# A change to a kernel

A Trainium2 kernel in raw Bass. Each change is traced through the code before it is run; then its result is given, and at the end why.

## The inputs

The reference program's inputs, by name, type and shape:

~~~text
x: float32 [12500, 128]
src: int32 [200000]
dst: int32 [200000]
edge_weight1: float32 [200000, 1]
L0_gnn_W1: float32 [256, 256]
L0_gnn_b1: float32 [256]
L0_gnn_W2: float32 [512, 128]
L0_gnn_b2: float32 [128]
L1_gnn_W_in: float32 [128, 128]
L1_gnn_b_in: float32 [128]
L1_gnn_Wq: float32 [2, 128, 128]
L1_gnn_bq: float32 [2, 128]
L1_gnn_Wk: float32 [2, 128, 128]
L1_gnn_bk: float32 [2, 128]
L1_gnn_Wv: float32 [2, 128, 128]
L1_gnn_bv: float32 [2, 128]
L1_gnn_We: float32 [2, 1, 128]
L1_gnn_Wskip: float32 [2, 128, 128]
L1_gnn_bskip: float32 [2, 128]
L1_gnn_Wbeta: float32 [2, 384, 1]
L1_gnn_bn_gamma: float32 [2, 128]
L1_gnn_bn_beta: float32 [2, 128]
~~~

## The kernel

This version passes the check below. Parts that the changes do not touch are left out, as marked.

~~~python
from contextlib import ExitStack, contextmanager
import concourse.bass as bass
from concourse import mybir
ALU = mybir.AluOpType
ACT = mybir.ActivationFunctionType
AX_X = mybir.AxisListType.X
F32 = mybir.dt.float32
I32 = mybir.dt.int32
P = 128
N = 12500
E = 200000
D = 128
# ... lines 13 to 20 left out
CH = 32
GR = 4
KG = CH // GR
STEPS = -(-(-(-E // P) + NB - 1) // (P)) * P
STEPS = STEPS if STEPS % (2 * CH) == 0 else STEPS + CH
NC_ = STEPS // CH
PAIRS = NC_ // 2
SJ = STEPS // P
HALVES = ((0, SJ // 2), (SJ // 2, SJ))
RW = 3 * P + 2
GB = 7
NG = NB // GB
GN = GB * P
# ... lines 34 to 36 left out
RING = 2 * CH
# ... lines 38 to 52 left out
        self.eng, self.sem, self.base, self.n = eng, sem, 0, 0
# ... lines 54 to 72 left out
def room(nc, phase):
    with ExitStack() as ctx:
        def sb(name, shape, dt=F32):
            return ctx.enter_context(nc.sbuf_tensor(f"{phase}_{name}", shape, dt))
        def psum(name, shape):
            return ctx.enter_context(nc.psum_tensor(f"{phase}_{name}", shape, F32))
        sems = []
        def sem(name):
            sems.append(nc.alloc_semaphore(f"{phase}_{name}"))
            return sems[-1]
        yield sb, psum, sem
# ... lines 84 to 89 left out
def declare(nc, t, ctx):
    def dram(name, shape, dt=F32):
        return nc.dram_tensor(name, shape, dt, kind="Internal").ap()
    def sb(name, shape, dt=F32):
        return ctx.enter_context(nc.sbuf_tensor(name, shape, dt))
    t.b_d = dram("block_of_step", [NC_, CH], I32)
    t.edge_d = dram("edge_records", [P, RK, STEPS])
    t.src_d = dram("source_records", [P, STEPS], I32)
    t.slot_d = dram("ring_place_of_step", [STEPS], I32)
    t.bank_d = dram("bank_of_step", [STEPS], I32)
    t.end_d = dram("step_groups_to_end_of_block", [NB], I32)
    t.need_d = dram("tile_groups_for_step", [STEPS], I32)
    t.top_d = dram("blocks_begun_at_step", [STEPS], I32)
# ... lines 103 to 109 stand in the diff
    t.r_d = dram("sage_own_part", [NP, D])
    t.u_d = dram("sage_own_hidden", [2, P, NP])
    t.g_d = dram("sage_hidden_transposed", [2, P, NP])
    t.z_d = dram("logits_and_x", [NP, D])
    t.hT_d = dram("conv_in_transposed", [P, NP])
    t.kv_d = dram("key_value", [NP, 2 * D])
# ... lines 116 to 122 left out
    t.ident = sb("identity", [P, P])
    t.minus = sb("minus_partition", [P, 1])
def declare_sums(nc, t, ctx):
    t.acc = ctx.enter_context(nc.sbuf_tensor("sums", [P, NB * AW], F32))
def setup_phase(nc, t, x, edge_rows, last_dst):
    with room(nc, "setup") as (sb, psum, sem):
# ... lines 129 to 164 left out
        rel = sb("rel", [P, SJ, P])
# ... lines 166 to 183 left out
        rows_in = [sem(f"rows_in{n}") for n in range(len(HALVES))]
        dst_ready, pen_step, rel_ready, pen_ready, srec_ready, turned, copied, tables_out, chain_v = (
            sem(k) for k in ("dst_ready", "pen_step", "rel_ready", "pen_ready", "srec_ready", "turned", "copied",
                             "tables_out", "chain_v"))
        by_row = "(j p) -> j p"
        with nc.Block() as block:
            @block.sync
            def _(sp):
                with nc.allow_non_contiguous_dma("small tables"):
                    sp.dma_start(lastd[:, :], last_dst.partition_broadcast(P)).then_inc(last_in, 16)
                    sp.dma_start(lastr[:, :], last_dst.rearrange(by_row, p=P)).then_inc(last_in, 16)
                    norm.sync(sp)
                    sp.wait_ge(rows_ready, 1)
                    for table, rows_i in ((t.slot_d, slot), (t.need_d, need), (t.last_d, lastuse), (t.bank_d, bank), (t.top_d, begun_i),
                                          (t.b_d.rearrange("c b -> (c b)"), bi)):
                        sp.dma_start(table.rearrange(by_row, p=P), rows_i[:, :]).then_inc(tables_out, 16)
# ... lines 200 to 209 stand in the diff
                        sp.dma_start(t.edge_d[:, :, P * lo:P * hi], erec[:, :, P * lo:P * hi]).then_inc(tables_out, 16)
                        sp.dma_start(t.src_d[:, P * lo:P * hi], srec_i[:, P * lo:P * hi]).then_inc(tables_out, 16)
# ... lines 212 to 218 stand in the diff
                pool.iota(part[:, :], [[0, 1]], 0, 1, allow_small_or_imprecise_dtypes=True).then_inc(iotas, 1)
                pool.iota(sval[:, :], [[P, SJ]], 0, 1, allow_small_or_imprecise_dtypes=True).then_inc(iotas, 1)
                pool.iota(svalm[:, :], [[P, SJ]], -1, 1, allow_small_or_imprecise_dtypes=True).then_inc(iotas, 1)
                pool.iota(first[:, :], [[P, SJ]], 1 - NB, 0, allow_small_or_imprecise_dtypes=True).then_inc(iotas, 1)
# ... lines 223 to 227 left out
                for n, (lo, hi) in enumerate(HALVES):
                    for j in range(lo, hi):
                        pool.indirect_dma_start(rec[:, j, :], None, edge_rows,
                                                bass.IndirectOffsetOnAxis(ap=ti[:, j:j + 1], axis=0)).then_inc(rows_in[n], 16)
                for n, (lo, hi) in enumerate(HALVES):
# ... lines 233 to 240 left out
            def _(dve):
# ... lines 242 to 259 left out
                dve.sem_inc(cols_ready, 1)
# ... lines 261 to 281 left out
                dve.sem_inc(rows_ready, 1)
# ... lines 283 to 287 left out
                def records(n):
# ... lines 289 to 293 left out
                    dve.sem_inc(dst_ready, 1)
# ... lines 295 to 300 left out
                    dve.sem_inc(rel_ready, 1)
# ... lines 302 to 331 left out
                dve.tensor_copy(srec[:, :, 4], rel[:, :, 0]).then_inc(srec_ready, 1)
                penalties(1)
            @block.tensor
            def _(pe):
                pe.wait_ge(cols_ready, 1)
                pe.transpose(psR[0:SJ, 0:P], tf[:, :], t.ident[:, :])
                pe.transpose(psR[0:SJ, P:2 * P], bf[:, :], t.ident[:, :]).then_inc(rows_turned, 1)
                for n, (lo, hi) in enumerate(HALVES):
                    pe.wait_ge(rel_ready, n + 1)
# ... lines 341 to 347 left out
            def _(act):
                def copies(n):
                    for j in range(*HALVES[n]):
# ... lines 351 to 353 left out
                        act.activation(srec_i[:, P * j:P * j + P], ps[:, j % 4, RK * P:4 * P], ACT.Copy).then_inc(copied, 1)
                act.sem_inc(norm.h_ready, 2)
# ... lines 356 to 379 left out
    last = NG // 2 - 1
# ... lines 381 to 387 left out
class Norm:
# ... lines 389 to 395 left out
    def moments(self, dve, chain, x, h):
# ... lines 397 to 399 left out
        dve.sem_inc(self.go_aggr, 1)
# ... lines 401 to 404 left out
    def coefficients(self, dve, chain, n, h):
# ... lines 406 to 408 left out
        dve.sem_inc(self.ln_ready, 1)
# ... lines 410 to 412 left out
    def apply(self, act, n, h, y, x):
        act.wait_ge(self.ln_ready, n + 1)
        for j in range(GB):
            last = act.activation(y[:, j, :], x[:, j, :], ACT.Relu, bias=self.shift[:, h, j:j + 1],
                                  scale=self.rstd[:, h, j:j + 1])
# ... lines 418 to 463 left out
class OwnHidden:
    def __init__(self, t, w1, b1, sb, psum, sem):
# ... lines 466 to 473 left out
        self.w_in, self.turned, self.copied, self.made, self.taken = (
            sem(f"own_{k}") for k in ("w_in", "turned", "copied", "made", "taken"))
        self.h_in, self.stored = ([sem(f"own_{k}{h}") for h in range(2)] for k in ("h_in", "stored"))
    def sync(self, sp):
        sp.dma_start(self.w1s[:, :], self.w1[0:P, :]).then_inc(self.w_in, 16)
        sp.dma_start(self.b1s[:, :], self.b1.rearrange("(c k) -> k c", k=P), allow_slow_non_contiguous=True).then_inc(self.w_in, 16)
    def vector(self, dve):
        pass
    def tensor(self, pe, turn):
        n, h, g = turn
        if isinstance(n, int) and n == 0:
            pe.wait_ge(self.w_in, 32)
        if not (isinstance(n, int) and n >= SPANS):
            pe.wait_ge(self.h_in[h], 16 * g + 16)
            if not (isinstance(n, int) and n == 0):
                pe.wait_ge(self.copied, n)
            pe.transpose(self.psT[:, 0:P], self.hb[:, h, 0, :], self.t.ident[:, :])
            pe.transpose(self.psT[:, P:SPAN], self.hb[:, h, 1, :], self.t.ident[:, :]).then_inc(self.turned, 1)
        if not (isinstance(n, int) and n == 0):
            pe.wait_ge(self.copied, n)
            if not (isinstance(n, int) and n == 1):
                pe.wait_ge(self.taken, 2 * n - 2)
            for c in range(2):
                last = pe.matmul(self.psH[:, c, :], self.w1s[:, P * c:P * c + P], self.hT[:, :], start=True, stop=True)
            last.then_inc(self.made, 1)
    def load(self, act, turn):
        n, h, g = turn
        act.dma_start(self.hb[:, h, :, :], block_rows(self.t.h_d)[:, bass.ds(n * 2, 2), :]).then_inc(self.h_in[h], 16)
    def scalar(self, act, turn):
        n, h, g = turn
        if isinstance(n, int) and n == 0:
            act.wait_ge(self.w_in, 32)
            self.load(act, (0, 0, 0))
            self.load(act, (1, 1, 0))
        if not (isinstance(n, int) and n >= SPANS):
            act.wait_ge(self.turned, n + 1)
            if not (isinstance(n, int) and n == 0):
                act.wait_ge(self.made, n)
            act.activation(self.hT[:, :], self.psT[:, 0:SPAN], ACT.Copy).then_inc(self.copied, 1)
            if not (isinstance(n, int) and n + 2 >= SPANS):
                self.load(act, (n + 2, h, g + 1))
        if not (isinstance(n, int) and n == 0):
            m, b, u = ahead(turn)
            act.wait_ge(self.made, m + 1)
            if not (isinstance(u, int) and u == 0):
                act.wait_ge(self.stored[b], 16 * u)
            for c in range(2):
                act.activation(self.out[:, b, c, :], self.psH[:, c, :], ACT.Identity,
                               bias=self.b1s[:, c:c + 1]).then_inc(self.taken, 1)
            act.wait_ge(self.taken, 2 * m + 2)
            act.dma_start(self.t.u_d.rearrange("c p n -> p c n")[:, :, bass.ds(m * SPAN, SPAN)],
# ... lines 525 to 528 left out
class OwnOutput:
    def __init__(self, t, w2, b2, sb, psum, sem):
# ... lines 531 to 537 left out
        self.w_in, self.ones_ready, self.made, self.taken = (sem(f"own_{k}") for k in ("w_in", "ones_ready", "made", "taken"))
        self.g_in, self.stored = ([sem(f"own_{k}{h}") for h in range(2)] for k in ("g_in", "stored"))
    def sync(self, sp):
        sp.dma_start(self.w2s[:, :, :], self.w2[0:HID, :].rearrange("(c k) o -> k c o", k=P)).then_inc(self.w_in, 16)
        sp.dma_start(self.b2s[:, :], self.b2.rearrange("(a d) -> a d", a=1)).then_inc(self.w_in, 16)
    def vector(self, dve):
        dve.memset(self.ones[:, :], 1.0).then_inc(self.ones_ready, 1)
    def tensor(self, pe, turn):
        n, h, g = turn
        if isinstance(n, int) and n == 0:
            pe.wait_ge(self.w_in, 32)
            pe.wait_ge(self.ones_ready, 1)
        if not (isinstance(n, int) and n >= SPANS):
            pe.wait_ge(self.g_in[h], 16 * g + 16)
            if not (isinstance(n, int) and n == 0):
                pe.wait_ge(self.taken, n)
            for j in range(2):
                at = self.ps[:, D * j:D * j + D]
                pe.matmul(at, self.ones[:, :], self.b2s[:, :], start=True, stop=False)
                for c in range(2):
                    last = pe.matmul(at, self.gb[:, h, c, P * j:P * j + P], self.w2s[:, c, :], start=False, stop=(c == 1))
            last.then_inc(self.made, 1)
    def load(self, act, turn):
        n, h, g = turn
        act.dma_start(self.gb[:, h, :, :], self.t.g_d.rearrange("c p n -> p c n")[:, :, bass.ds(n * SPAN, SPAN)]).then_inc(self.g_in[h], 16)
    def scalar(self, act, turn):
        n, h, g = turn
        if isinstance(n, int) and n == 0:
            self.load(act, (0, 0, 0))
            self.load(act, (1, 1, 0))
        if not (isinstance(n, int) and n >= SPANS):
            act.wait_ge(self.made, n + 1)
            if not (isinstance(g, int) and g == 0):
                act.wait_ge(self.stored[h], 16 * g)
            act.activation(self.out[:, h, :, :], self.ps[:, 0:2 * D].rearrange("p (j d) -> p j d", d=D), ACT.Copy).then_inc(self.taken, 1)
            if not (isinstance(n, int) and n + 2 >= SPANS):
                self.load(act, (n + 2, h, g + 1))
            act.wait_ge(self.taken, n + 1)
            act.dma_start(block_rows(self.t.r_d)[:, bass.ds(n * 2, 2), :], self.out[:, h, :, :]).then_inc(self.stored[h], 16)
# ... lines 577 to 579 left out
def sage_edges(nc, t, table, src_cols, tag, own, weight, bias, keeps):
    with room(nc, tag) as (sb, psum, sem):
        own = own(t, weight, bias, sb, psum, sem)
        msg = sb("msg", [P, RING * MW])
        sel = sb("sel", [P, RING, P])
        src = sb("src", [P, 2, SB], I32)
        rel = sb("rel", [P, STEPS]) if keeps else None
        slot = sb("slot", [1, STEPS], I32)
        bank = sb("bank", [1, STEPS], I32)
        need = sb("need", [1, STEPS // EARLY], I32)
# ... lines 590 to 595 stand in the diff
        ones_set, rel_in, slot_in, need_in, ends_in, last_in, go_p = (
            sem(k) for k in ("ones_set", "rel_in", "slot_in", "need_in", "ends_in", "last_in", "go_p"))
        src_in = [sem(f"src_in{b}") for b in range(2)]
        gathered = [sem(f"gathered{k}") for k in range(RG)]
        place_free, tiles_in, away_ready, sel_built, sel_ready, sums_ready, bank_free, chain_v = (
            sem(k) for k in ("place_free", "tiles_in", "away_ready", "sel_built", "sel_ready", "sums_ready", "bank_free", "chain_v"))
        with nc.Block() as block:
            @block.sync
            def _(sp):
                def load_src(b, n):
                    sp.dma_start(src[:, b, :], src_cols[:, bass.ds(n * SB, SB)]).then_inc(src_in[b], 16)
                def landed(k, half):
                    sp.wait_ge(gathered[k], 16 * GR * half + 16 * GR)
                    sp.sem_inc(tiles_in, 1)
                def half_lap(half, first):
                    for k in range(RG):
                        landed(k, half)
                        if k >= BEHIND or not first:
                            last = sp.value_load(lastuse[0:1, bass.ds(half * RG + (k - BEHIND), 1)],
                                                 min_val=1, max_val=STEPS // GR)
                            sp.wait_ge(sums_ready, last)
                            sp.sem_inc(place_free, 1)
                load_src(0, 0)
                load_src(1, 1)
                sp.sem_inc(place_free, RG)
                sp.dma_start(lastuse[:, :], t.last_d[0:TILES].rearrange("(a g e) -> a g e", a=1, e=GR)[:, :, GR - 1],
                             allow_slow_non_contiguous=True).then_inc(last_in, 16)
                if keeps:
                    sp.dma_start(rel[:, :], t.edge_d[:, 0, :]).then_inc(rel_in, 16)
# ... lines 625 to 647 left out
            def _(pool):
                def gather(b, k, n):
                    pool.wait_ge(place_free, n)
                    pool.sem_inc(go_p, 1)
                    for i in range(GR):
                        j = k * GR + i
                        pool.indirect_dma_start(
                            msg[:, j * MW:j * MW + D], None, table,
                            bass.IndirectOffsetOnAxis(ap=src[:, b, j:j + 1], axis=0)).then_inc(gathered[k], 16)
                for g in range(LAPS):
                    for b in range(2):
                        pool.wait_ge(src_in[b], 16 * g + 16)
                        for k in range(RG):
                            gather(b, k, g * (2 * RG) + (b * RG + k + 1))
                pool.wait_ge(src_in[0], 16 * LAPS + 16)
# ... lines 663 to 665 left out
            def _(act):
                def release(c, h, g, k):
# ... lines 668 to 673 left out
                    if keeps:
                        act.wait_ge(sel_built, KG * c + k + 1)
                    elif k % (KG // 2) == 0:
                        act.wait_ge(sel_in[h][k // (KG // 2)], 16 * g + 16)
                    act.sem_inc(sel_ready, 1)
                def build(c, h, g, k, used):
                    if used is not None:
                        act.wait_ge(sums_ready, KG * used + k + 1)
# ... lines 682 to 684 left out
                    for i in range(GR):
                        act.activation(sel[:, lo + i, :], t.iota[:, :], ACT.Abs,
                                       bias=rel[:, bass.ds(c * CH + (k * GR + i), 1)], scale=-1.0).then_inc(away_ready, 1)
                    act.wait_ge(away_ready, CH * c + (GR * k + GR))
                    act.activation(sel[:, lo:lo + GR, :], sel[:, lo:lo + GR, :], ACT.Relu, bias=1.0,
                                   scale=-1.0).then_inc(sel_built, 1)
                    if k == KG - 1:
# ... lines 692 to 697 stand in the diff
                        act.wait_ge(sums_ready, KG * used + (q + 1) * (KG // 2))
                    act.dma_start(sel[:, h * CH + q * half:h * CH + (q + 1) * half, :].rearrange("p s w -> p (s w)"),
                                  t.sel_d[bass.ds(c, 1), :, q * half * P:(q + 1) * half * P]
                                  .rearrange("a p w -> p (a w)")).then_inc(sel_in[h][q], 16)
                def following(c, h, g, k, used):
                    if keeps:
                        build(c, h, g, k, used)
                    elif k % (KG // 2) == KG // 2 - 1:
                        fetch(c, h, k // (KG // 2), used)
                def chunk(n, h, g, used):
# ... lines 708 to 713 stand in the diff
                    for h in range(2):
                        n = g * 2 + h
                        chunk(n, h, g, n - 1 if n > 0 else None)
                if keeps:
                    act.wait_ge(rel_in, 16)
                act.wait_ge(need_in, 32)
                for k in range(KG):
                    following(0, 0, 0, k, None)
                pair(0)
                for g in range(1, 2 * LAPS + 1):
                    pair(g)
                for n in range(4 * LAPS + 2, NC_ - 1):
# ... lines 726 to 734 stand in the diff
                chain = Chain(dve, chain_v)
                def flush(block, b):
                    end = dve.value_load(ends[0:1, bass.ds(block, 1)], min_val=1, max_val=STEPS // GR)
                    dve.wait_ge(sums_ready, end)
                    chain.link(dve.tensor_copy(t.acc[:, bass.ds(block * MW, MW)], ps[:, b * 512:b * 512 + MW]))
                    dve.memset(ps[:, b * 512:b * 512 + MW], 0.0).then_inc(bank_free, 1)
                own.vector(dve)
# ... lines 742 to 748 left out
            def _(pe):
                places = [pe.alloc_register(f"{tag}_slot{i}") for i in range(CH // 2)]
# ... lines 751 to 753 left out
                def loaded(regs, tab, at, top):
                    pe.load(regs, tab[0:1, bass.ds(at, len(regs))])
                    return [pe.snap(r, min_val=0, max_val=top) for r in regs]
                def chunk_sums(g, h):
                    c2 = g * 4 + 2 * h
                    for k in range(KG):
                        q = k // (KG // 2)
                        if k % (KG // 2) == 0:
                            at = loaded(places, slot, (c2 + q) * (CH // 2), RING - 1)
                            to = loaded(banks, bank, (c2 + q) * (CH // 2), SUM_BANKS - 1)
                        pe.wait_ge(sel_ready, g * (2 * KG) + (h * KG + k + 1))
                        for i in range(GR):
                            j = (k * GR + i) % (CH // 2)
# ... lines 767 to 772 stand in the diff
                        chunk_sums(g, h)
                for g in range(2 * LAPS + 1):
                    pair(g)
                for g in range(2 * LAPS + 1, PAIRS):
# ... lines 777 to 779 left out
def sage_dense(nc, t, w1, w2):
    with room(nc, "sage_dense") as (sb, psum, sem):
# ... lines 782 to 785 left out
        own = sb("own", [P, 2, 2, GN])
# ... lines 787 to 789 left out
        psT = psum("ps_turn", [P, 1024])
        psH = psum("ps_hid", [P, 2, 1024])
        psP = psum("ps_proj", [P, 1024])
        w_in, mean_ready, turned, copied, hid_made, both_ready, hid_ready, out_made, nbr_ready, inv_ready, chain_v = (
            sem(k) for k in ("w_in", "mean_ready", "turned", "copied", "hid_made", "both_ready", "hid_ready", "out_made",
# ... lines 795 to 798 left out
        with nc.Block() as block:
            @block.sync
            def _(sp):
                def load(n):
                    if n >= 2:
                        sp.wait_ge(both_ready, 2 * n - 2)
                    sp.dma_start(own[:, n % 2, :, :], nodes(t.u_d, n)).then_inc(own_in[n % 2], 16)
                sp.dma_start(w1s[:, :], w1[P:2 * P, :]).then_inc(w_in, 16)
                sp.dma_start(w2s[:, :, :], w2[HID:2 * HID, :].rearrange("(c k) o -> k c o", k=P)).then_inc(w_in, 16)
# ... lines 808 to 823 left out
            def _(dve):
# ... lines 825 to 834 left out
                def add_own(n):
                    dve.wait_ge(hid_made, n + 1)
                    dve.wait_ge(own_in[n % 2], 16 * (n // 2) + 16)
                    for c in range(2):
                        if n >= 1:
                            dve.wait_ge(hid_ready, 2 * n - 1 + c)
                        dve.tensor_tensor(both[:, c, :], psH[:, c, 0:GN], own[:, n % 2, c, :], ALU.add).then_inc(both_ready, 1)
# ... lines 842 to 848 left out
            def _(pe):
# ... lines 850 to 873 left out
                pe.wait_ge(w_in, 32)
# ... lines 875 to 883 left out
            def _(act):
                def copy(n):
# ... lines 886 to 888 left out
                    act.activation(aT[:, n % 2, :], psT[:, 0:GN], ACT.Copy).then_inc(copied, 1)
                def rectify(n):
# ... lines 891 to 893 left out
                    for c in range(2):
                        act.wait_ge(both_ready, 2 * n + c + 1)
                        act.activation(hid[:, n % 2, c, :], both[:, c, :], ACT.Relu).then_inc(hid_ready, 1)
                def take(n):
# ... lines 898 to 900 left out
                    act.activation(nbr[:, n % 2, :, :], psP[:, 0:GN].rearrange("p (j d) -> p j d", d=D), ACT.Copy).then_inc(nbr_ready, 1)
# ... lines 902 to 912 left out
def project_weights(sp, t, w_in, ws, bs, web, a, layer):
    for w, b, lo, name in ((t.wq, t.bq, 0, "q"), (ws, bs, 0, "k"), (ws, bs, D, "v")):
        sp.dma_start(w[:, lo:lo + D], a[f"L1_gnn_W{name}"][layer]).then_inc(w_in, 16)
        sp.dma_start(b[:, lo:lo + D], a[f"L1_gnn_b{name}"][layer].partition_broadcast(P)).then_inc(w_in, 16)
    sp.dma_start(web[:, :], a["L1_gnn_We"][layer].rearrange("a d -> (a d)").partition_broadcast(P)).then_inc(w_in, 16)
# ... lines 918 to 924 left out
def output_project(nc, t, a):
    with room(nc, "output") as (sb, psum, sem):
# ... lines 927 to 943 left out
        half = sb("half", [P, 2, GB])
# ... lines 945 to 951 left out
        w_in, w_ready, mean_ready, y_ready, down_ready, exp_done, tot_ready, lse_ready, z_ready, var_ready = (
            sem(k) for k in ("w_in", "w_ready", "mean_ready", "y_ready", "down_ready", "exp_done", "tot_ready", "lse_ready",
# ... lines 954 to 968 left out
        with nc.Block() as block:
            @block.sync
            def _(sp):
                def load(n):
                    if n >= 3:
                        sp.wait_ge(z_ready, n - 2)
                        sp.wait_ge(exp_done, n - 2)
                    sp.dma_start(y[:, n % 3, :, :], block_rows(t.r_d)[:, n * GB:(n + 1) * GB, :]).then_inc(r_in[n % 3], 16)
# ... lines 977 to 979 left out
                sp.dma_start(win[:, :], a["L1_gnn_W_in"]).then_inc(w_in, 16)
                sp.dma_start(bin_[:, :], a["L1_gnn_b_in"].rearrange("(k a) -> k a", a=1),
                             allow_slow_non_contiguous=True).then_inc(w_in, 16)
# ... lines 983 to 1030 left out
            def _(dve):
# ... lines 1032 to 1063 left out
                dve.wait_ge(w_in, 144)
# ... lines 1065 to 1080 left out
            def _(pe):
# ... lines 1082 to 1105 left out
                pe.wait_ge(w_in, 144)
# ... lines 1107 to 1119 left out
            def _(act):
# ... lines 1121 to 1130 left out
                def apply(n):
# ... lines 1132 to 1134 left out
                    for j in range(GB):
                        at = n * GB + j
                        last = act.activation(hn[:, n % 2, j, :], z_of(n)[:, j, :], ACT.Relu, bias=away[:, at:at + 1],
                                              scale=rstd[:, at:at + 1])
                    last.then_inc(hn_ready, 1)
                def copy(n):
# ... lines 1141 to 1143 left out
                    act.activation(hT[:, n % 2, :], psT[:, 0:GN], ACT.Copy).then_inc(copied, 1)
                def enter(n):
                    act.wait_ge(win_done, n + 1)
                    act.activation(res_of(n), psW[:, 0:GN], ACT.Relu, bias=bin_[:, 0:1]).then_inc(res_ready, 1)
                exponentials(0, 0, GB)
                act.wait_ge(w_in, 144)
# ... lines 1150 to 1162 left out
def chunk(g, half):
    return g * 2 + half, half, g
# ... lines 1165 to 1172 left out
SELG = 4
# ... lines 1174 to 1177 left out
LASTK = -(-(-(-E // P) + NB - 1 - (NC_ - 1) * CH) // GR)
LASTP = LASTK * GR // PAIR
LEAD = 3
assert NEAR < LASTK <= KG
assert HEADS * CH == P
def groups(a):
    c = a[0]
    return LASTK if isinstance(c, int) and c == NC_ - 1 else KG
def slots_of(a, b):
    if a is None:
        return [(None, 0, LASTP * PAIR, (0, LASTP))]
    last = groups(a) - 1
    slots = [(k, ADDS[k - NEAR], ADDS[k - NEAR + 1], PAIRS_OF[k - NEAR]) for k in range(NEAR, last)]
    return slots + [(last, ADDS[last - NEAR], CH, (PAIRS_OF[last - NEAR][0], KP))]
def conv_edges(nc, t, tag):
    with room(nc, tag) as (sb, psum, sem):
        HR = HEADS * CH
# ... lines 1195 to 1201 stand in the diff
        pen = sb("pen", [HR, 2, PW])
        stp = sb("stp", [P, 2, CH, HK])
        score = sb("score", [P, 2, HEADS, CH])
        qwe = sb("qwe", [P, HEADS, CH])
        fwd = sb("fwd", [HR, P])
# ... lines 1207 to 1221 left out
        psQ = psum("ps_query", [P, 4, 512])
        psC = psum("ps_sums", [P, BANKS, 512])
        psM = psum("ps_small", [P, 512])
        rows = psM[0:HR, 0:P]
        psFac = psM[:, 256:256 + HEADS]
# ... lines 1227 to 1242 stand in the diff
            sem(k) for k in ("below_ready", "expo_ready", "expo_turned", "pv_ready", "sums_ready", "ps_used"))
        def sums_of(h, step):
            w = (step % PAIR) * AW
            return psC[:, (KP * h + step // PAIR) % BANKS, w:w + AW]
# ... lines 1247 to 1249 left out
            n = min(OWN, NB - part * OWN)
            return psC[:, part % BANKS, 0:n * QW].rearrange("p (j w) -> p j w", w=QW), n
        def slots(h, k):
            return kv[:, h * CH + k * GR:h * CH + k * GR + GR, :]
# ... lines 1254 to 1265 stand in the diff
                        sp.wait_ge(scored, c + 1)
# ... lines 1267 to 1281 stand in the diff
                    c, h, g = a
                    pool.wait_ge(src_in[h], 16 * g + 16)
                    for k in range(groups(a)):
                        pool.wait_ge(sums_ready, KP * c + 2 * k + 2)
                        pool.sem_inc(go_p, 1)
                        for i in range(GR):
                            j = k * GR + i
                            pool.indirect_dma_start(
                                kv[:, h * CH + j, :], None, t.kv_d,
                                bass.IndirectOffsetOnAxis(ap=src[:, h, j:j + 1], axis=0)).then_inc(gathered[h * KG + k], 16)
                with pool.Fori(0, PAIRS - 1) as g:
                    for h in range(2):
                        gathers(chunk(g, h))
                for h in range(2):
                    gathers(chunk(PAIRS - 1, h))
            @block.vector
            def _(dve):
# ... lines 1299 to 1301 left out
                for s, n in ((scored, 2), (wd_used, 2), (blk_used, 2), (q_used, 2), (ps_used, 2)):
                    dve.sem_inc(s, n)
# ... lines 1304 to 1306 left out
                def multiply(a, k):
                    c, h, g = a
                    keys = slots(h, k)[:, :, 0:D].rearrange("p (b s) d -> p b s d", s=2)
                    dve.wait_ge(q_ready, KG * c + k + 1 + SELG)
                    dve.wait_ge(gathered[h * KG + k], 16 * GR * g + 16 * GR)
# ... lines 1312 to 1317 left out
                def edge_term(a, k):
                    c, h, g = a
                    if k == 0:
                        dve.wait_ge(wd_in[h], 96 * g + 96)
                    w = wd[:, h, 0, k * GR:k * GR + GR].rearrange("p (b s) -> p b s", s=2)
                    dve.tensor_tensor(qwe[:, :, k * GR:k * GR + GR].rearrange("p h (b s) -> p b s h", s=2),
                                      query(k)[:, :, :, D:QW], bc(w, 3, [P, 2, 2, HEADS]), ALU.mult).then_inc(q_used, 1)
# ... lines 1325 to 1334 left out
                def blocks_of(b, half):
                    c, h, g = b
                    if half == 0:
                        dve.wait_ge(blk_in[h], 16 * g + 16)
                        dve.sem_inc(go_v, 1)
                    dve.load(regs, blk[0:1, h, half * (CH // 2):(half + 1) * (CH // 2)])
                    if half == 1:
                        dve.sem_inc(blk_used, 1)
# ... lines 1343 to 1349 left out
                def softmax(b, fill):
# ... lines 1351 to 1353 left out
                    dve.wait_ge(q_used, KG * c + groups(b) + 2)
# ... lines 1355 to 1357 left out
                    dve.tensor_tensor(near, near, bc(wd[:, h, 1, :], 1, [P, HEADS, CH]), ALU.add).then_inc(scored, 1)
# ... lines 1359 to 1405 left out
                    dve.sem_inc(wd_used, 1)
# ... lines 1407 to 1460 left out
                stages(chunk(0, 1), chunk(0, 0))
                for g in range(PAIRS - 1):
                    stages(chunk(g + 1, 0), chunk(g, 1))
                    stages(chunk(g + 1, 1), chunk(g + 1, 0))
                stages(None, chunk(PAIRS - 1, 1))
            @block.tensor
            def _(pe):
                pe.sem_inc(q_ready, SELG)
                pe.sem_inc(sums_ready, 2 * KP)
# ... lines 1470 to 1472 left out
                def blocks_of(a, half):
                    c, h, g = a
                    if half == 0:
                        pe.wait_ge(blk_in[h], 16 * g + 16)
                        pe.sem_inc(go_t, 1)
                    pe.load(regs, blk[0:1, h, half * (CH // 2):(half + 1) * (CH // 2)])
# ... lines 1479 to 1485 stand in the diff
                                         t.qreg[:, bass.ds(at[(k * GR + i) % (CH // 2)] * QW, QW)], start=True, stop=True)
                    last.then_inc(q_ready, 1)
                def sums(b, lo, hi):
                    c, h, g = b
                    for j in range(lo, hi):
                        k = j // (GR // PAIR)
                        if j % (GR // PAIR) == 0:
                            pe.wait_ge(pv_ready, KG * c + k + 1)
                            if k % 2 == 0:
                                pe.wait_ge(sel_in[k // 2 % (SELG // 2)], 16 * ((KG * c + k) // SELG) + 16)
                        pe.wait_ge(ps_used, KP * c + j + (1 if h == 0 and j < 2 else 0))
                        for step in range(PAIR * j, PAIR * j + PAIR):
                            last = pe.matmul(sums_of(h, step), sel[:, k % SELG, step % GR, :],
                                             kv[:, h * CH + step, DEN:2 * D], start=True, stop=True)
                        last.then_inc(sums_ready, 1)
                def stages(a, b, following):
                    c, h, g = b
                    at = loaded()
                    pe.wait_ge(scored, c + 1 + 2)
                    pe.sem_inc(go_t, 1)
                    pe.transpose(rows, score[:, h, :, :].rearrange("p h t -> p (h t)"), t.ident[:, :]).then_inc(rows_ready, 1)
# ... lines 1507 to 1511 left out
                    pe.sem_inc(go_t, 1)
                    pe.transpose(psExp, expo[:, :], t.ident[0:HR, 0:HR])
                    pe.wait_ge(fac_ready, c + 1)
                    pe.sem_inc(go_t, 1)
# ... lines 1516 to 1534 left out
                at = blocks_of(chunk(0, 0), 0)
                pe.wait_ge(own_taken, FIRST_OWN)
                for k in range(KG):
                    if k == KG // 2:
                        at = blocks_of(chunk(0, 0), 1)
                    queries(chunk(0, 0), k, at)
                    make_queries(*OWN_PARTS[k])
                pe.wait_ge(own_taken, OWN_PARTS[-1][1])
                queries(chunk(0, 1), 0, blocks_of(chunk(0, 1), 0))
                stages(chunk(0, 1), chunk(0, 0), chunk(1, 0))
                for g in range(PAIRS - 2):
                    stages(chunk(g + 1, 0), chunk(g, 1), chunk(g + 1, 1))
                    stages(chunk(g + 1, 1), chunk(g + 1, 0), chunk(g + 2, 0))
                stages(chunk(PAIRS - 1, 0), chunk(PAIRS - 2, 1), chunk(PAIRS - 1, 1))
                stages(chunk(PAIRS - 1, 1), chunk(PAIRS - 1, 0), None)
# ... lines 1550 to 1556 stand in the diff
                    half = q % (SELG // 2)
                    act.wait_ge(sums_ready, KP * c + 2 * (2 * q + 1) + 2 + 2 * KP - 2 * SELG)
# ... lines 1559 to 1603 stand in the diff
                    stages(chunk(g + 1, 1), chunk(g + 1, 0), chunk(g + 2, 0))
                stages(chunk(PAIRS - 1, 0), chunk(PAIRS - 2, 1), chunk(PAIRS - 1, 1))
                stages(chunk(PAIRS - 1, 1), chunk(PAIRS - 1, 0), None)
                stages(None, chunk(PAIRS - 1, 1), None)
def conv_after(nc, t, layer, a, out):
    final = layer == LAYERS - 1
    with room(nc, f"after{layer}") as (sb, psum, sem):
# ... lines 1611 to 1638 left out
        w_in, p_in, w_ready, p_ready, front_ready, out_ready, skip_ready, xr_ready, turned, copied = (
            sem(k) for k in ("w_in", "p_in", "w_ready", "p_ready", "front_ready", "out_ready", "skip_ready", "xr_ready",
# ... lines 1641 to 1644 left out
        rel_ready, new_ready, proj_ready, qkv_ready, back_turned, lifted, res_ready, h_out, chain_v, chain_p = (
            sem(k) for k in ("rel_ready", "new_ready", "proj_ready", "qkv_ready", "back_turned", "lifted", "res_ready",
# ... lines 1647 to 1662 left out
        with nc.Block() as block:
            @block.sync
            def _(sp):
                def load(n):
                    sp.dma_start(hT[:, columns(n)], t.hT_d[:, columns(n)]).then_inc(h_in[n], 16)
                sp.dma_start(web[:, :], a["L1_gnn_We"][layer].rearrange("a d -> (a d)").partition_broadcast(P)).then_inc(w_in, 16)
                sp.dma_start(wskip[:, :], a["L1_gnn_Wskip"][layer]).then_inc(w_in, 16)
                sp.dma_start(wbeta[:, :], a["L1_gnn_Wbeta"][layer].rearrange("(k d) a -> d (k a)", k=3),
                             allow_slow_non_contiguous=True).then_inc(w_in, 16)
                sp.dma_start(bskip[:, :], a["L1_gnn_bskip"][layer].rearrange("(d a) -> d a", a=1),
                             allow_slow_non_contiguous=True).then_inc(w_in, 16)
                load(0)
                load(1)
                sp.dma_start(gamma[:, :], a["L1_gnn_bn_gamma"][layer].rearrange("(d a) -> d a", a=1)).then_inc(w_in, 16)
                sp.dma_start(beta[:, :], a["L1_gnn_bn_beta"][layer].rearrange("(d a) -> d a", a=1)).then_inc(w_in, 16)
# ... lines 1678 to 1700 left out
            def _(dve):
# ... lines 1702 to 1726 left out
                dve.wait_ge(w_in, 96)
# ... lines 1728 to 1748 left out
                def new(n):
                    dve.wait_ge(rel_ready, n + 1)
# ... lines 1751 to 1778 left out
            def _(pool):
# ... lines 1780 to 1791 left out
                pool.wait_ge(w_in, 96)
# ... lines 1793 to 1805 left out
            def _(pe):
# ... lines 1807 to 1848 left out
                pe.wait_ge(w_in, 96)
# ... lines 1850 to 1866 left out
            def _(act):
                def enter(n):
# ... lines 1869 to 1871 left out
                    act.activation(xrT[:, n % 3, :], psX, ACT.Identity, bias=bskip[:, 0:1]).then_inc(xr_ready, 1)
                def copy(n):
                    act.wait_ge(turned, n + 1)
                    act.activation(outT[:, n % 3, :], psO, ACT.Copy).then_inc(copied, 1)
# ... lines 1876 to 1880 left out
                def rectify(n):
                    if n >= 3:
                        act.wait_ge(new_ready, n - 2)
                    act.activation(xrT[:, n % 3, :], x_of(n), ACT.Relu, bias=shift[:, 0:1],
                                   scale=mul[:, 0:1]).then_inc(rel_ready, 1)
                act.wait_ge(w_in, 96)
# ... lines 1887 to 1952 left out
~~~

## The check

Each version is built for the chip and then run in the instruction-level simulator with its race detector on. The run must end, and the outputs must be finite and agree with the reference within bounds. A version can fail by a data race, a semaphore race, a deadlock, NaN or inf, wrong values, a read of memory that it has not written, or a refusal by the build. The simulator fills memory that was never written with NaN and refuses most reads of bytes that still belong to an earlier tile. The race detector takes semaphore waits and drains, with what follows from them, as order. Queue order serves between TensorE's matmuls and transposes, except in the row-tile case below; on another engine it does not order a compute instruction's write after an earlier compute instruction's read, whatever the distance. It also counts as data races, when nothing orders them, two engines on one PSUM bank and 32-partition quadrant, reads included; two matmuls from different row tiles of one tiling mode into one bank and quadrant; and two Pool instructions in which different Q7 cores both read or both write the same 16 partitions, the cores being counted from each operand's start partition. A wait on an engine's compute instruction covers its earlier compute instructions. Most reads of SBUF or PSUM bytes last written under another tensor's name are refused, padding included.

## Change 1, to the kernel above

~~~diff
--- before.py
+++ after.py
@@ -103,7 +103,7 @@
     t.last_d = dram("step_groups_to_last_use", [STEPS], I32)
     t.sel_d = dram("selections", [NC_, P, CH * P])
     t.step_d = dram("step_records", [STEPS, HK])
-    t.place_d = dram("place_rows", [NC_, CH * P])
+    t.selT_d = dram("selections_turned", [NC_, P, CH * P])
     t.pen_d = dram("run_penalties", [STEPS, PW])
     t.h_d = dram("sage_in", [NP, D])
     t.p_d = dram("sage_hidden_projected", [NP, D])
@@ -200,10 +200,7 @@
                     sp.wait_ge(ends_ready, 1)
                     sp.dma_start(t.end_d.rearrange("(p a) -> p a", a=1), endg[0:NB, :],
                                  allow_slow_non_contiguous=True).then_inc(tables_out, 16)
-                    places = t.place_d.rearrange("(j a) (b e) -> (a b) j e", a=P // CH, e=P)
                     for n, (lo, hi) in enumerate(HALVES):
-                        sp.wait_ge(rel_ready, n + 1)
-                        sp.dma_start(places[:, lo:hi, :], rel[:, lo:hi, :]).then_inc(tables_out, 16)
                         sp.wait_ge(pen_ready, n + 1)
                         sp.dma_start(t.pen_d.rearrange("(j p) w -> p j w", p=P)[:, lo:hi, :], pen[:, lo:hi, :]).then_inc(tables_out, 16)
                         sp.wait_ge(copied, hi)
@@ -212,7 +209,7 @@
                     sp.wait_ge(srec_ready, 1)
                     sp.dma_start(t.step_d.rearrange("(j p) w -> p j w", p=P), srec[:, :, :],
                                  allow_slow_non_contiguous=True).then_inc(tables_out, 16)
-                    sp.wait_ge(tables_out, 16 * (8 + 4 * len(HALVES)))
+                    sp.wait_ge(tables_out, 16 * (8 + 3 * len(HALVES)))
             @block.gpsimd
             def _(pool):
                 pool.iota(t.iota[:, :], [[1, P]], 0, 0, allow_small_or_imprecise_dtypes=True).then_inc(iotas, 1)
@@ -590,6 +587,10 @@
         newest = sb("newest", [1, STEPS // GR], I32)
         ends = sb("ends", [1, NB], I32)
         lastuse = sb("lastuse", [1, GROUPS], I32)
+        selT = sb("selT", [P, 2, GR * P]) if keeps else None
+        psS = psum("ps_sel", [P, 2, 512]) if keeps else None
+        sel_turned, selT_taken = sem("sel_turned"), sem("selT_taken")
+        selT_out = [sem(f"selT_out{b}") for b in range(2)]
         ps = psum("ps_sums", [P, SUM_BANKS * 512])
         sel_out = [sem(f"sel_out{h}") for h in range(2)]
         sel_in = [[sem(f"sel_in{h}{q}") for q in range(2)] for h in range(2)]
@@ -692,6 +693,14 @@
                         act.wait_ge(sel_built, KG * c + KG)
                         act.dma_start(t.sel_d[bass.ds(c, 1), :, :].rearrange("a p w -> p (a w)"),
                                       sel[:, h * CH:h * CH + CH, :].rearrange("p s w -> p (s w)")).then_inc(sel_out[h], 16)
+                def keep_turned(c, k):
+                    n = c * KG + k
+                    act.wait_ge(sel_turned, n + 1)
+                    if n >= 2:
+                        act.wait_ge(selT_out[n % 2], 16 * (n // 2))
+                    act.activation(selT[:, n % 2, :], psS[:, n % 2, :], ACT.Copy).then_inc(selT_taken, 1)
+                    act.wait_ge(selT_taken, n + 1)
+                    act.dma_start(t.selT_d[c, :, k * GR * P:(k + 1) * GR * P], selT[:, n % 2, :]).then_inc(selT_out[n % 2], 16)
                 def fetch(c, h, q, used):
                     half = CH // 2
                     if used is not None:
@@ -708,6 +717,8 @@
                     for k in range(KG):
                         release(n, h, g, k)
                         following(n + 1, 1 - h, g + h, k, used)
+                        if keeps and n + k > 0:
+                            keep_turned(*divmod(n * KG + k - 1, KG))
                         if k == OWN_AT and n <= SPANS:
                             own.scalar(act, (n, h, g))
                 def pair(g):
@@ -726,9 +737,13 @@
                     chunk(n, n % 2, n // 2, n - 1)
                 for k in range(KG):
                     release(NC_ - 1, 1, PAIRS - 1, k)
+                    if keeps:
+                        keep_turned(*divmod((NC_ - 1) * KG + k - 1, KG))
                 if keeps:
+                    keep_turned(NC_ - 1, KG - 1)
                     for h in range(2):
                         act.wait_ge(sel_out[h], 16 * PAIRS)
+                        act.wait_ge(selT_out[h], 16 * (NC_ * KG // 2))
                 own.finish(act)
             @block.vector
             def _(dve):
@@ -767,6 +782,13 @@
                             last = pe.matmul(ps[:, bass.ds(to[j] * 512, MW)], sel[:, h * CH + k * GR + i, :],
                                              msg[:, bass.ds(at[j] * MW, MW)], start=False, stop=False, skip_group_check=True)
                         last.then_inc(sums_ready, 1)
+                        if keeps:
+                            n = (g * 2 + h) * KG + k
+                            if n >= 2:
+                                pe.wait_ge(selT_taken, n - 1)
+                            for i in range(GR):
+                                last = pe.transpose(psS[:, n % 2, P * i:P * i + P], sel[:, h * CH + k * GR + i, :], t.ident[:, :])
+                            last.then_inc(sel_turned, 1)
                 def pair(g):
                     for h in range(2):
                         own.tensor(pe, (g * 2 + h, h, g))
@@ -1195,7 +1217,6 @@
         kv = sb("kv", [P, RING, 2 * D])
         sel = sb("sel", [P, SELG, GR, P])
         selT = sb("selT", [P, SELG, GR * P])
-        place = sb("place", [P, 2, 2 * GR * P])
         src = sb("src", [P, 2, CH], I32)
         wd = sb("wd", [P, 2, 2, CH])
         blk = sb("blk", [1, 2, CH], I32)
@@ -1227,16 +1248,14 @@
         edges_of_run = run[:, :].rearrange("p (s w) -> p s w", s=2)[:, :, 0:CH]
         heads = t.ident[:, ::CH]
         psExp = psM[:, 264:264 + HR]
-        wd_in, blk_in, src_in, place_in = (
-            [sem(f"{k}{h}") for h in range(2)] for k in ("wd_in", "blk_in", "src_in", "place_in"))
-        sel_in = [sem(f"sel_in{q}") for q in range(SELG // 2)]
+        wd_in, blk_in, src_in = (
+            [sem(f"{k}{h}") for h in range(2)] for k in ("wd_in", "blk_in", "src_in"))
+        sel_in, selT_in = ([sem(f"{k}{q}") for q in range(SELG // 2)] for k in ("sel_in", "selT_in"))
         gathered = [sem(f"gathered{k}") for k in range(2 * KG)]
         own_made, own_taken = sem("own_made"), sem("own_taken")
         go_v, go_p, go_t, chain_v = (sem(k) for k in ("go_v", "go_p", "go_t", "chain_v"))
-        scored, wd_used, rel_used, blk_used, away_ready = (
-            sem(k) for k in ("scored", "wd_used", "rel_used", "blk_used", "away_ready"))
-        sel_ready, selT_ready, awayT_ready, place_used, q_ready, q_used = (
-            sem(k) for k in ("sel_ready", "selT_ready", "awayT_ready", "place_used", "q_ready", "q_used"))
+        scored, wd_used, blk_used, q_ready, q_used = (
+            sem(k) for k in ("scored", "wd_used", "blk_used", "q_ready", "q_used"))
         rows_ready, drop_ready, fac_exp, fac_ready = (
             sem(k) for k in ("rows_ready", "drop_ready", "fac_exp", "fac_ready"))
         below_ready, expo_ready, expo_turned, pv_ready, sums_ready, ps_used = (
@@ -1254,12 +1273,7 @@
         with nc.Block() as block:
             @block.sync
             def _(sp):
-                flat = t.place_d.rearrange("c n -> (c n)")
                 steps = t.b_d.rearrange("c n -> (c n)")
-                def places(c, h, g, q):
-                    sp.wait_ge(place_used, 4 * c + q + 1)
-                    sp.dma_start(place[:, q % 2, :], flat[bass.ds(c * (CH * P) + q * (2 * GR * P), 2 * GR * P)]
-                                 .partition_broadcast(P)).then_inc(place_in[q % 2], 16)
                 for g in range(PAIRS):
                     for h in range(2):
                         c = g * 2 + h
@@ -1267,15 +1281,11 @@
                         sp.dma_start(src[:, h, :], t.src_d[:, bass.ds(c * CH, CH)]).then_inc(src_in[h], 16)
                         sp.wait_ge(wd_used, c + 1)
                         sp.dma_start(wd[:, h, :, :], t.edge_d[:, 1:3, bass.ds(c * CH, CH)]).then_inc(wd_in[h], 16)
-                        places(c, h, g, 0)
-                        places(c, h, g, 1)
                         sp.wait_ge(blk_used, c + 1)
                         sp.dma_start(blk[:, h, :], steps[bass.ds(c * CH, CH)].rearrange("(a n) -> a n", a=1)).then_inc(blk_in[h], 16)
                         for k in range(HEADS):
                             sp.dma_start(pen[CH * k:CH * k + CH, h, :], t.pen_d[bass.ds(c * CH, CH), :]).then_inc(wd_in[h], 16)
                         sp.dma_start(stp[:, h, :, :], t.step_d[bass.ds(c * CH, CH), :].partition_broadcast(P)).then_inc(wd_in[h], 16)
-                        places(c, h, g, 2)
-                        places(c, h, g, 3)
             @block.gpsimd
             def _(pool):
                 def gathers(a):
@@ -1479,7 +1489,9 @@
                     return loaded()
                 def queries(a, k, at):
                     c, h, g = a
-                    pe.wait_ge(selT_ready, KG * c + k + 1)
+                    pe.wait_ge(q_used, KG * c + k + 1)
+                    if k % 2 == 0:
+                        pe.wait_ge(selT_in[k // 2 % (SELG // 2)], 16 * ((KG * c + k) // SELG) + 16)
                     for i in range(GR):
                         last = pe.matmul(psQ[:, 2 * (k % 2) + i // 2, (i % 2) * QW:(i % 2) * QW + QW],
                                          selT[:, k % SELG, P * i:P * i + P],
@@ -1550,7 +1562,6 @@
                 stages(None, chunk(PAIRS - 1, 1), None)
             @block.scalar
             def _(act):
-                act.sem_inc(place_used, 2)
                 def select(b, q):
                     c, h, g = b
                     lo, hi = 2 * q, min(2 * q + 2, groups(b))
@@ -1559,45 +1570,34 @@
                     act.dma_start(sel[:, 2 * half:2 * half + hi - lo, :, :].rearrange("p k i w -> p (k i w)"),
                                   t.sel_d[bass.ds(c, 1), :, lo * GR * P:hi * GR * P]
                                   .rearrange("a p w -> p (a w)")).then_inc(sel_in[half], 16)
-                def select_turned(a, k):
+                def select_turned(a, q):
                     c, h, g = a
-                    q = k // 2
-                    if k % 2 == 0:
-                        act.wait_ge(place_in[q % 2], 32 * c + (16 * (q // 2) + 16))
-                    act.wait_ge(q_used, KG * c + k + 1)
-                    act.activation(selT[:, k % SELG, :], place[:, q % 2, (k % 2) * GR * P:(k % 2 + 1) * GR * P], ACT.Abs,
-                                   bias=t.minus[:, 0:1]).then_inc(awayT_ready, 1)
-                    act.wait_ge(awayT_ready, KG * c + k + 1)
-                    if k % 2 == 1:
-                        act.sem_inc(place_used, 1)
-                    act.activation(selT[:, k % SELG, :], selT[:, k % SELG, :], ACT.Relu, bias=1.0,
-                                   scale=-1.0).then_inc(selT_ready, 1)
+                    lo, hi = 2 * q, min(2 * q + 2, groups(a))
+                    half = q % (SELG // 2)
+                    act.wait_ge(q_ready, KG * c + 2 * q + SELG - 2)
+                    act.dma_start(selT[:, 2 * half:2 * half + hi - lo, :].rearrange("p k w -> p (k w)"),
+                                  t.selT_d[bass.ds(c, 1), :, lo * GR * P:hi * GR * P]
+                                  .rearrange("a p w -> p (a w)")).then_inc(selT_in[half], 16)
                 def stages(a, b, following):
                     c, h, g = b
                     select(b, 0)
                     select(b, 1)
                     if a is not None:
-                        select_turned(a, 2)
+                        select_turned(a, 1)
                     act.wait_ge(drop_ready, c + 1)
                     act.activation(fac[:, :], drop[:, :], ACT.Exp).then_inc(fac_exp, 1)
                     act.wait_ge(below_ready, c + 1)
                     act.activation(expo[:, :], below[:, :], ACT.Exp).then_inc(expo_ready, 1)
                     if a is not None:
-                        for k in range(3, 6):
-                            select_turned(a, k)
+                        select_turned(a, 2)
+                        select_turned(a, 3)
                     select(b, 2)
-                    if a is not None:
-                        select_turned(a, 6)
                     select(b, 3)
-                    if a is not None and groups(a) == KG:
-                        select_turned(a, 7)
                     if following is not None:
-                        for k in range(2):
-                            select_turned(following, k)
-                for k in range(KG):
-                    select_turned(chunk(0, 0), k)
-                for k in range(2):
-                    select_turned(chunk(0, 1), k)
+                        select_turned(following, 0)
+                for q in range(KG // 2):
+                    select_turned(chunk(0, 0), q)
+                select_turned(chunk(0, 1), 0)
                 stages(chunk(0, 1), chunk(0, 0), chunk(1, 0))
                 with act.Fori(0, PAIRS - 2) as g:
                     stages(chunk(g + 1, 0), chunk(g, 1), chunk(g + 1, 1))
~~~

### Trace

1. Hunks in order.
- `place_d` becomes `selT_d` [NC_, P, CH*P].
- Setup drops the two `places` stores and their `rel_ready` waits; the `tables_out` total becomes 8 + 3 per half.
- `sage_edges` gains `selT` (2 x 512 fp32), `psS` (two 2 KiB banks), `sel_turned`, `selT_taken`, `selT_out[2]`.
- ACT gains `keep_turned`, called one group late in `chunk`, in the tail, and once more at the end, plus final `selT_out` waits.
- PE gains four transposes after each group's sums.
- `conv_edges` loses `place` and its semaphores, gains `selT_in[2]`; sync loses the `places` loads.
- PE `queries` waits on `q_used` and `selT_in`.
- ACT `select_turned` becomes a DMA per pair of groups.

2. Sizes. ceil(200000/128) = 1563. With NB = 98 (from GB = 7, consistent with SPANS of two blocks), 1563 + 97 = 1660, rounded up to STEPS = 1664. So NC_ = 52, PAIRS = 26, SJ = 13, KG = 8, LASTK = 7.

3. Setup count. Stores per half are now `pen_d`, `edge_d`, `src_d`, which is three; two halves give six, against four each before. The sum 8 + 6 matches `16 * (8 + 3 * len(HALVES))`. Does removing sync's `rel_ready` wait expose a store? `pen` has `pen_ready`, and the records have `copied`; PE still waits on `rel_ready` itself. Nothing there needs the removed wait.

4. Layout of `selT_d`. The transpose puts sel[edge, slot] at psS[slot, P*i + edge], and the store places it at columns k*512 + i*128 + edge of row `slot`. The old `place` row was (step, edge) compared with the partition, so the content is the same 0/1 matrix. Four 128-column fp32 transposes fill exactly one 2 KiB bank, and nothing accumulates, so bits cleared by a later one do no harm; the Trainium skill's PSUM page says four transposes packed into one bank this way are fine.

5. Buffers of the turned path. PE for index n waits `selT_taken >= n - 1`: for n = 2 that is 1, meaning ACT has copied index 0 out of bank 0; for n = 415 it is 414, index 413. ACT reads bank n%2 only after `sel_turned >= n + 1`. ACT overwrites selT[n%2] after `selT_out[n % 2] >= 16 * (n // 2)`: n = 2 waits 16, n = 415 waits 16*207. The DMA follows `selT_taken >= n + 1`. Indices run 0..406 in chunks 0..50, 407..414 in the tail, 415 last: 416, or 208 per half, equal to `NC_ * KG // 2`. These counts agree.

6. Can ACT rebuild `sel` while a transpose still reads it? `build(n+1, ..., k, n-1)` waits on PE only through `sums_ready`, and the transposes come after that increment. But before chunk n's step k, ACT has already run `keep_turned` to index 8n+k-2, which waits `sel_turned >= 8n+k-1`. The old occupant is index 8(n-1)+k = 8n+k-8, which is covered. For n = 1, k = 0: index 0 is overwritten, and chunk 0's k = 7 waited index 6. No race.

7. Does the new ACT wait on PE close a cycle with `own`? ACT in chunk 0:
   - k = 0: `release`, `following`; `n + k > 0` is false, so no `keep_turned`. Then `if k == OWN_AT and n <= SPANS: own.scalar(...)`.
   - k = 1: `release`, `following`, then `keep_turned(0, 0)`, which does `act.wait_ge(sel_turned, 1)`. Only after it, in the same trip, comes the `OWN_AT` test.

   PE in `pair(0)`: `own.tensor(pe, (0, 0, 0))` comes before `chunk_sums(0, 0)`. `OwnHidden.tensor` with n = 0 does `pe.wait_ge(self.h_in[h], 16 * g + 16)`, that is h_in[0] >= 16. `OwnOutput.tensor` does the same on `g_in[0]`.

8. Who raises h_in[0]? Only `load`, and `load(act, (0, 0, 0))` is called only inside `scalar` at n = 0, on ACT. Its `sync` method loads only weights and bias. So unless `own.scalar` has run before k = 1's `keep_turned`, the ring is: ACT waits `sel_turned >= 1`; PE gives that after group 0's transposes; PE stands at `own.tensor` waiting for h_in[0]; the load stands behind ACT's own wait. It is closed for every OWN_AT from 1 to 7, including 1, because `keep_turned` precedes `own.scalar` in the trip. Only OWN_AT = 0 opens it.

9. Did the version before have that ring? In chunk 0 `used` is None, so `build` has no `sums_ready` wait and `release` waits on ACT's own `sel_built`, apart from the left-out lines 668 to 673. ACT could reach any OWN_AT without PE having passed group 0, so the old code allowed any value. The value of OWN_AT is on a left-out line. A named position in 0..KG-1, reached after PE has had time to turn the span, reads as a place inside the chunk, not its first trip; that is likelihood, not proof.

10. Later turns, for completeness. At chunk 1, k = 1, ACT waits index 8, so PE must pass `own.tensor` turn 1: h_in[1] was loaded in scalar turn 0, `copied >= 1` came from turn 0, and `taken >= 2n-2` is skipped at n = 1. In a middle chunk n, `copied >= n` and `taken >= 2n-2` come from scalar turn n-1, during chunk n-1. The ring exists only at the start.

11. Conv counts. `q_ready` starts at SELG = 4. `select_turned(a, q)` replaces groups 8c+2q-4 and 8c+2q-3; their completion makes q_ready 8c+2q-2+4 = 8c+2q+2, equal to `KG * c + 2 * q + SELG - 2`. PE waits `16 * ((8c+k)//4) + 16` on half k//2%2: k = 0 gives 16, k = 4 of chunk 0 gives 32, one DMA per half per four groups. In chunk 51, q = 3 fetches one group (6..7), and `queries` stops at group 6 if it follows `groups`, which the left-out PE lines decide. `q_used` starts at 2, so `8c+k+1` frees the psQ pair of group index minus 2, as ACT's wait did before.

12. Conv order on ACT. `select_turned(a, 2)` needs queries 0, 1 of a, and `select_turned(a, 3)` needs 2, 3; the old `select_turned(a, 5)` at the same place already needed `q_used >= 8c+6`, that is groups 0..3 consumed. No tighter dependence. `selT_d` is fully stored before the sage block ends by `act.wait_ge(selT_out[h], ...)`.

13. Space. `psS` needs two banks beside `SUM_BANKS` and the own buffers; SUM_BANKS is left out, so the total cannot be formed. SBUF grows by 4 KiB in the keeping phase and shrinks in conv.

14. Weighing. Data order, layout and counts close. The one place that does not close from the printed lines is chunk 0: `keep_turned(0, 0)` makes ACT wait for PE's first group ahead of the `own.scalar` that issues the load PE needs first. With any OWN_AT above 0 that stalls on every schedule. The forecast is a deadlock at the start of the keeping SAGE pass; the residual doubt is OWN_AT = 0, and, less, the PSUM total.

Verdict before the run: it deadlocks (chance of passing: 30 in 100).

### Result

The version deadlocked.

~~~text
DeadlockException: Deadlock detected!
simulate(): machine quiescent with 12 timeline(s) still parked — deadlock:
  Core 0: PE waits for ACT, ACT waits for PE.
  The program has branches, so an instruction said to be still to come may never run.
  Core 0: PE is stuck at I-25501 (Matmult, kernel.py:487): first_own_h_in0 (Sem105) is 0 and must be >= 16. ACT I-11652 (DMACopy, kernel.py:498) would add 16, but comes 17 instructions after I-11616, where ACT is stuck; 24 more instructions would add to it.
  Core 0: ACT is stuck at I-11616 (Activation, kernel.py:701): first_sel_turned (Sem109) is 0 and must be >= 1. PE I-25625 (Matmult, kernel.py:790) would add 1, but comes 19 instructions after I-25501, where PE is stuck; 415 more instructions would add to it.
  Core 0: SP is stuck at I-1101 (EventSemaphore, just before kernel.py:615): first_sums_ready (Sem149) is 0 and must be >= 1. PE I-25621 (Matmult, kernel.py:782) would add 1, but 
~~~

## Trying a fix

Steps 7 and 8 found this ring: PE at line 487 wants `first_own_h_in0` >= 16, while ACT at 701 wants `first_sel_turned` >= 1, 17 instructions before the load at 498. Issuing both first loads before `pair(0)` works for any OWN_AT.

~~~diff
--- before.py
+++ after.py
@@ -501,6 +501,4 @@
         if isinstance(n, int) and n == 0:
             act.wait_ge(self.w_in, 32)
-            self.load(act, (0, 0, 0))
-            self.load(act, (1, 1, 0))
         if not (isinstance(n, int) and n >= SPANS):
             act.wait_ge(self.turned, n + 1)
@@ -560,7 +558,4 @@
     def scalar(self, act, turn):
         n, h, g = turn
-        if isinstance(n, int) and n == 0:
-            self.load(act, (0, 0, 0))
-            self.load(act, (1, 1, 0))
         if not (isinstance(n, int) and n >= SPANS):
             act.wait_ge(self.made, n + 1)
@@ -731,4 +726,6 @@
                 for k in range(KG):
                     following(0, 0, 0, k, None)
+                own.load(act, (0, 0, 0))
+                own.load(act, (1, 1, 0))
                 pair(0)
                 for g in range(1, 2 * LAPS + 1):
~~~

PE can now finish own turn 0 and group 0 before ACT reaches `keep_turned(0, 0)`. Turn 1 needs only `copied` from turn 0, which stands in chunk 0. Each load still runs once, so the `h_in` and `g_in` counts stay as they were, and no space is added. Left are faults that the deadlock hid: the conv counts of `q_ready` and `selT_in`, and the alignment of `psS` to its banks. Chance of passing: 83 in 100.

The patched version passed the check.

The run confirms the cure: PE gets its first input without ACT passing `keep_turned`, and the conv counts and `psS` held in the simulator; the patched version was not run on a chip. One forecast is false: turn 1 does not need "only `copied`", since `pe.wait_ge(self.h_in[h], 16 * g + 16)` needs `h_in[1]` too. No order is added and the turned store stays. `OwnOutput` had no ring; its loads move for the shared call. That the fix works for any `OWN_AT` rests on the printed code; only the one value on the left-out line was run.

## Why change 1 failed

An engine that waits in order cannot issue a load that stands behind its own wait. Where the awaited engine needs that load before it can end the wait, the load has to come before the wait, or from an engine that the wait does not hold. The rule comes from the code and the message. In the kernel before, none of the printed lines made ACT wait for PE's sums or transposes in chunk 0 ahead of the load (`used` is None), so it reached the load. A chip would hang too (not run), since these are true semaphore waits on in-order queues.

The trace in hindsight. The forecast was right. Steps 7 and 8 decided it, and they hold. `OWN_AT` stands on a left-out line, so steps 9 and 14 left a likelihood; the result settles it: ACT stuck ahead of the load means it is not 0. Step 9's claim that the old code allowed any value is not shown: it rests on the left-out lines 668 to 673 of `release`, and the printed `half_lap` holds back later `tiles_in` counts behind `sums_ready` waits, so a late `OWN_AT` could have depended on PE there. NB = 98 in step 2 was also inferred, and step 11 rested on left-out `queries` callers; the patched version passed with those counts. The PSUM doubt of step 13 is settled as well: the program was built and simulated.

To carry over. When a wait on another engine is added, above all in a loop's first trip, list what that engine must receive first, and check that nothing it needs stands behind the new wait.
